# A change to a kernel

A Trainium2 kernel in raw Bass. Each change is traced through the code before it is run; then its result is given, and at the end why.

## The inputs

From the reference program:

~~~python
kernel_name = 'mk_cond_resid_d2_seqx_r8_666c73'
~~~

The reference program's inputs, by name, type and shape:

~~~text
x: float32 [128, 32, 512]
itok_B_0_31: int32 [128]
itok_B_0_23: int32 [128]
L0_cond_weights: float32 [32, 32, 32]
L0_cond_biases: float32 [32, 1, 32]
L1_cond_W: float32 [512, 512]
L1_cond_b: float32 [512]
L1_cond_lora_As: float32 [32, 512, 16]
L1_cond_lora_Bs: float32 [32, 16, 512]
~~~

## The kernel

This version passes the check below. Lines that stand in the diff are not repeated here, as marked.

~~~python
from contextlib import ExitStack
import concourse.bass as bass
from concourse import mybir
BATCH, ROWS, FEAT = 128, 32, 512
SLOTS, RANK = 32, 16
P = 128
PER_TILE = P // ROWS
TILES = BATCH // PER_TILE
CHUNKS = FEAT // P
# ... lines 10 to 15 stand in the diff
    f32r = mybir.dt.float32r
# ... lines 17 to 23 stand in the diff
        return tiles[t] if isinstance(t, int) else tiles[bass.ds(t, 1)].rearrange("a p f -> (a p) f")
    ctx = ExitStack()
    with ctx:
        def sb(name, shape, dt=fp32):
            return ctx.enter_context(nc.sbuf_tensor(name, shape, dt))
        def ps(name, shape):
            return ctx.enter_context(nc.psum_tensor(name, shape, fp32))
# ... lines 31 to 56 stand in the diff
        w_blk = [sb(f"w_blk{u}", [P, 2, P], f32r) for u in range(2)]
# ... lines 58 to 99 stand in the diff
        out_moved = [sem(f"out_moved{u}") for u in range(2)]
        def in_pairs(eng, step):
            pairs = TILES // 2
            for u in range(2):
                step(u, u, 0, TILES)
            with eng.Fori(1, pairs - 3) as pair:
                for u in range(2):
                    step(2 * pair + u, u, pair, TILES)
            for pair in range(pairs - 3, pairs):
                for u in range(2):
                    t = 2 * pair + u
                    step(t, u, pair, TILES - 1 - t)
        def is_first(pair):
            return isinstance(pair, int) and pair == 0
        def four_of(which, t, engine):
            return nc.values_load_multi_w_load_instructions(
# ... lines 116 to 140 stand in the diff
                    sp.wait_ge(x_lo_done, t - 1)
                sp.dma_start(x_raw[u][:], tile_of(x_t, t)).then_inc(x_in[u], 16)
            def take_b(t, u):
                slots = four_of(1, t, mybir.EngineType.SP)
                for j in range(PER_TILE):
# ... lines 146 to 157 stand in the diff
                    sp.wait_ge(b_done, t + 1)
                    take_b(t + 2, u)
                if left >= 5:
                    load_x(t + 5, 1 - u)
            in_pairs(sp, step)
            for u in range(2):
# ... lines 164 to 213 stand in the diff
                    act.wait_ge(b_done, t)
# ... lines 215 to 220 stand in the diff
                for j in range(PER_TILE):
                    rows = slice(ROWS * j, ROWS * (j + 1))
# ... lines 223 to 339 stand in the diff
                dve.tensor_tensor(h_m[:].rearrange("p (j a r) -> p j a r", j=PER_TILE, a=2),
                                  h.to_broadcast([P, PER_TILE, 2, RANK]),
                                  h_mask[:].rearrange("p (j a r) -> p j a r", j=PER_TILE, a=2),
# ... lines 343 to 352 stand in the diff
                dve.tensor_tensor(out_sb[u][:, 0:HALF], out_ps[u][:, 0, 0:HALF], bias1[:, 0:HALF], ALU.add)
                dve.tensor_tensor(out_sb[u][:, HALF:], out_ps[u][:, 1, o_at[u]:o_at[u] + HALF],
                                  bias1[:, HALF:], ALU.add).then_inc(out_moved[u], 1)
            in_pairs(dve, step)
        @block.tensor
# ... lines 358 to 389 stand in the diff
                pe.wait_ge(x2t_hi_done, t + 1)
                pe.wait_ge(a_done, t + 1)
                if not is_first(pair):
                    pe.wait_ge(out_moved[u], pair)
                for k in range(CHUNKS):
                    part(second_out, x2t_hi[u][:, k, :], w_cat[:, 0, k, second[u]], start=(k == 0))
                    part(second_out, x2t_hi[u][:, k, :], w_cat[:, 1, k, second[u]])
                pe.wait_ge(x2t_lo_done, t + 1)
# ... lines 398 to 407 stand in the diff
                    part(first_out, x2t_hi[u][:, k, :], w_cat[:, 0, k, 0:HALF], start=(k == 0))
                    part(first_out, x2t_hi[u][:, k, :], w_cat[:, 1, k, 0:HALF])
                for k in range(CHUNKS):
                    part(first_out, x2t_lo[u][:, k, :], w_cat[:, 0, k, 0:HALF])
                halves = [(first_out, b_t[u][:, 0:HALF]),
                          (out_ps[u][:, 1, o_at[u]:o_at[u] + HALF], b_t[u][:, HALF:])]
                pe.wait_ge(b_done, t + 1)
                pe.wait_ge(ht_hi_done, t + 1)
                for o, b in halves:
                    part(o, ht_hi[:], b)
                pe.wait_ge(ht_lo_done, t + 1)
                for o, b in halves:
                    last = part(o, ht_lo[:], b, stop=True)
                last.then_inc(out_done, 1)
            in_pairs(pe, step)
    return nc
_INS = ['x', 'itok_B_0_31', 'itok_B_0_23', 'L0_cond_weights', 'L0_cond_biases', 'L1_cond_W', 'L1_cond_b',
        'L1_cond_lora_As', 'L1_cond_lora_Bs']
def kernel(**inputs):
    import numpy as np
    import concourse.bacc as bacc
    from concourse.bass_utils import run_bass_kernel_spmd
    nc = bacc.Bacc("TRN2", target_bir_lowering=False, num_devices=1)
    arrays, args = {}, []
    for name in _INS:
        a = np.ascontiguousarray(inputs[name])
        arrays[f"in_{name}"] = a
        args.append(nc.dram_tensor(f"in_{name}", a.shape, mybir.dt.from_np(a.dtype), kind="ExternalInput").ap())
    out = nc.dram_tensor("out", (BATCH, ROWS, FEAT), mybir.dt.float32, kind="ExternalOutput").ap()
    build(nc, *args, out)
    result = run_bass_kernel_spmd(nc, [arrays], core_ids=[0])
    return result.results[0]["out"]
~~~

## The check

Each version is built for the chip and then run in the instruction-level simulator with its race detector on. The run must end, and the outputs must be finite and agree with the reference within bounds. A version can fail by a data race, a semaphore race, a deadlock, NaN or inf, wrong values, a read of memory that it has not written, or a refusal by the build. The simulator fills memory that was never written with NaN and refuses most reads of bytes that still belong to an earlier tile.

## Change 1, to the kernel above

~~~diff
--- before.py
+++ after.py
@@ -10,6 +10,7 @@
 HALF = FEAT // 2
 HCOLS = PER_TILE * RANK
 SCALING = 2.0
+PARTS = 4
 WROW = 2 * (HALF + HCOLS)
 def build(nc, x, subj, slot, w0, b0, w1, b1, lora_a, lora_b, out):
     fp32 = mybir.dt.float32
@@ -17,7 +18,6 @@
     i32 = mybir.dt.int32
     ALU = mybir.AluOpType
     AX = mybir.AxisListType
-    ACT = mybir.ActivationFunctionType
     x_t = x.rearrange("(n b) c f -> n (b c) f", b=PER_TILE)
     out_t = out.rearrange("(n b) c f -> n (b c) f", b=PER_TILE)
     def tile_of(tiles, t):
@@ -31,26 +31,21 @@
         def sem(name):
             return ctx.enter_context(nc.semaphore(name))
         index = sb("index", [1, 2, BATCH], i32)
-        subj_row = sb("subj_row", [SLOTS, BATCH], i32)
-        subj_f = sb("subj_f", [SLOTS, BATCH])
-        number = sb("number", [SLOTS, 1], i32)
-        number_f = sb("number_f", [SLOTS, 1])
-        one_hot = sb("one_hot", [SLOTS, BATCH])
-        b0_rows = sb("b0_rows", [SLOTS, P])
-        bias0 = sb("bias0", [P, TILES])
         ident = sb("ident", [P, P])
-        eye_rows = sb("eye_rows", [P, ROWS])
+        ones = sb("ones", [1, P])
+        spread = sb("spread", [ROWS, PER_TILE, ROWS])
         h_mask = sb("h_mask", [P, P])
+        lo_rows = sb("lo_rows", [P, 1])
+        b0_row = sb("b0_row", [1, SLOTS, ROWS])
+        b0_all = sb("b0_all", [P, SLOTS, ROWS])
+        b1_row = sb("b1_row", [1, FEAT])
+        bias1 = sb("bias1", [P, FEAT])
         w_nat = sb("w_nat", [P, CHUNKS, FEAT])
-        w_sum = sb("w_sum", [P, CHUNKS, FEAT])
         w_cat = sb("w_cat", [P, 2, CHUNKS, WROW], f32r)
-        bias1 = sb("bias1", [P, FEAT])
-        s_raw = sb("s_raw", [P, SLOTS, ROWS])
-        s_sum = sb("s_sum", [P, SLOTS, ROWS])
+        s_raw = sb("s_raw", [ROWS, SLOTS, ROWS])
         s_all = sb("s_all", [P, SLOTS, 2, ROWS], f32r)
         a_raw = sb("a_raw", [P, SLOTS, CHUNKS * RANK])
         a_all = sb("a_all", [P, SLOTS, 2, CHUNKS * RANK], f32r)
-        lo_rows = sb("lo_rows", [P, 1])
         x_raw = [sb(f"x_raw{u}", [P, FEAT]) for u in range(2)]
         x_hi = [sb(f"x_hi{u}", [P, FEAT], f32r) for u in range(2)]
         x_lo = [sb(f"x_lo{u}", [P, FEAT], f32r) for u in range(2)]
@@ -58,42 +53,49 @@
         b_raw = [sb(f"b_raw{u}", [P, FEAT]) for u in range(2)]
         b_mid = sb("b_mid", [P, FEAT], f32r)
         b_t = [sb(f"b_t{u}", [P, FEAT], f32r) for u in range(2)]
-        x2 = sb("x2", [P, FEAT])
         spare = sb("spare", [P, 1])
+        bias0 = [sb(f"bias0{u}", [P, 1, P]) for u in range(2)]
+        x2t = sb("x2t", [P, CHUNKS, P])
         x2t_hi = [sb(f"x2t_hi{u}", [P, CHUNKS, P], f32r) for u in range(2)]
         x2t_lo = [sb(f"x2t_lo{u}", [P, CHUNKS, P], f32r) for u in range(2)]
         h_m = sb("h_m", [P, P])
         ht_hi = sb("ht_hi", [P, P], f32r)
         ht_lo = sb("ht_lo", [P, P], f32r)
         out_sb = [sb(f"out_sb{u}", [P, FEAT]) for u in range(2)]
-        x2_ps = ps("x2_ps", [P, FEAT])
-        x2t_ps = ps("x2t_ps", [P, CHUNKS, P])
+        x2t_ps = ps("x2t_ps", [P, CHUNKS, 2, P])
         ht_ps = ps("ht_ps", [P, P])
+        b1_ps = ps("b1_ps", [P, FEAT])
         out_ps = [ps(f"out_ps{u}", [P, 2, FEAT]) for u in range(2)]
         wt_ps = [out_ps[0][:, 0, :], out_ps[0][:, 1, :], out_ps[1][:, 0, :], out_ps[1][:, 1, :]]
+        s_ps = [out_ps[1][:, n, :].rearrange("p (s d) -> p s d", s=SLOTS // 2) for n in range(2)]
+        b0_ps = x2t_ps[:].rearrange("p (n k) h d -> p n (k h d)", n=2)
         a_at = [HALF, 2 * HALF + HCOLS]
         second = [slice(HALF, 2 * HALF + HCOLS), slice(HALF + HCOLS, WROW)]
         h_at = [0, HALF]
         o_at = [HCOLS, 0]
-        index_in, subj_in, b0_in, b1_in, s_in = (sem(n) for n in (
-            "index_in", "subj_in", "b0_in", "b1_in", "s_in"))
-        a_in = [sem(f"a_in{n}") for n in range(2)]
+        subj_in, slot_in, b0_in, b1_in, s_in = (sem(n) for n in (
+            "subj_in", "slot_in", "b0_in", "b1_in", "s_in"))
+        a_in = [sem(f"a_in{n}") for n in range(PARTS)]
         w_in = [sem(f"w_in{c}") for c in range(CHUNKS)]
         x_in = [sem(f"x_in{u}") for u in range(2)]
         b_in = [sem(f"b_in{u}") for u in range(2)]
         stored = [sem(f"stored{u}") for u in range(2)]
-        consts, blanks, masks, blocks_zeroed = sem("consts"), sem("blanks"), sem("masks"), sem("blocks_zeroed")
-        as_float, one_hot_done, b0_spread, bias0_raw, bias0_done = (sem(n) for n in (
-            "as_float", "one_hot_done", "b0_spread", "bias0_raw", "bias0_done"))
-        wt_done, w_summed, w_hi_done, w_lo_done = (sem(n) for n in (
-            "wt_done", "w_summed", "w_hi_done", "w_lo_done"))
-        s_summed, s_hi_done, s_lo_done = sem("s_summed"), sem("s_hi_done"), sem("s_lo_done")
+        ident_zeroed, ident_done, ones_done, spread_done = (sem(n) for n in (
+            "ident_zeroed", "ident_done", "ones_done", "spread_done"))
+        mask_zeroed, masks_done, blocks_zeroed = sem("mask_zeroed"), sem("masks_done"), sem("blocks_zeroed")
+        s_summed, s_spread, s_hi_done, s_lo_done = (sem(n) for n in (
+            "s_summed", "s_spread", "s_hi_done", "s_lo_done"))
+        b0_spread, b0_done, b1_spread, b1_done = (sem(n) for n in (
+            "b0_spread", "b0_done", "b1_spread", "b1_done"))
+        w_summed, wt_done, w_hi_done, w_lo_done = (sem(n) for n in (
+            "w_summed", "wt_done", "w_hi_done", "w_lo_done"))
         a_hi_done, a_lo_done = sem("a_hi_done"), sem("a_lo_done")
+        bias0_done = sem("bias0_done")
         b_mid_done, b_done = sem("b_mid_done"), sem("b_done")
         x_hi_done, x_lo_done = sem("x_hi_done"), sem("x_lo_done")
         blk_done, a_done = sem("blk_done"), sem("a_done")
-        x2_done, x2_moved, x2t_done, x2t_hi_done, x2t_lo_done = (sem(n) for n in (
-            "x2_done", "x2_moved", "x2t_done", "x2t_hi_done", "x2t_lo_done"))
+        x2t_parts, x2t_summed, x2t_hi_done, x2t_lo_done = (sem(n) for n in (
+            "x2t_parts", "x2t_summed", "x2t_hi_done", "x2t_lo_done"))
         h_done, h_masked, ht_done, ht_hi_done, ht_lo_done = (sem(n) for n in (
             "h_done", "h_masked", "ht_done", "ht_hi_done", "ht_lo_done"))
         out_done = sem("out_done")
@@ -116,25 +118,24 @@
                 index[0:1, which, bass.ds(t * PER_TILE, PER_TILE)], engines=[engine],
                 min_val=0, max_val=SLOTS - 1,
                 skip_runtime_bounds_check_because="indices name one of the SLOTS")[1]
-        def half_slots(n):
-            return slice(SLOTS // 2 * n, SLOTS // 2 * (n + 1))
+        def slots_of(n, parts):
+            return slice(SLOTS // parts * n, SLOTS // parts * (n + 1))
         def w_block(part, c):
             at = P * c + (HCOLS if c >= CHUNKS // 2 else 0)
             return w_cat[:, part, :, at:at + P]
-        def w_sum_block(c):
-            return w_sum[:, :, P * c:P * (c + 1)]
+        def wt_block(c):
+            return wt_ps[c].rearrange("p (k o) -> p k o", k=CHUNKS)
         block = ctx.enter_context(nc.Block())
         @block.sync
         def _(sp):
-            sp.dma_start(index[:, 0, :], subj.rearrange("(a n) -> a n", a=1)).then_inc(index_in, 16)
-            for j in range(PER_TILE):
-                sp.dma_start(s_raw[ROWS * j:ROWS * (j + 1)], w0.rearrange("s c d -> c s d")).then_inc(s_in, 16)
-            for n in range(2):
-                sp.dma_start(a_raw[:, half_slots(n), :],
-                             lora_a[half_slots(n)].rearrange("s (p k) r -> p s (k r)", k=CHUNKS)).then_inc(a_in[n], 16)
-            sp.dma_start(index[:, 1, :], slot.rearrange("(a n) -> a n", a=1)).then_inc(index_in, 16)
+            sp.dma_start(s_raw[:], w0.rearrange("s c d -> c s d")).then_inc(s_in, 16)
+            sp.dma_start(index[:, 0, :], subj.rearrange("(a n) -> a n", a=1)).then_inc(subj_in, 16)
             for c in range(CHUNKS):
                 sp.dma_start(w_nat[:, c, :], w1[P * c:P * (c + 1), :]).then_inc(w_in[c], 16)
+            sp.dma_start(index[:, 1, :], slot.rearrange("(a n) -> a n", a=1)).then_inc(slot_in, 16)
+            for n in range(PARTS):
+                sp.dma_start(a_raw[:, slots_of(n, PARTS), :],
+                             lora_a[slots_of(n, PARTS)].rearrange("s (p k) r -> p s (k r)", k=CHUNKS)).then_inc(a_in[n], 16)
             def load_x(t, u):
                 if not isinstance(t, int) or t >= 2:
                     sp.wait_ge(x_hi_done, t - 1)
@@ -146,12 +147,11 @@
                     rows = lora_b[bass.ds(slots[j], 1)]
                     sp.dma_start(b_raw[u][32 * j:32 * j + 32, :],
                                  rows.to_broadcast([2, RANK, FEAT])).then_inc(b_in[u], 16)
-            sp.wait_ge(index_in, 32)
+            load_x(2, 0)
+            sp.wait_ge(slot_in, 16)
             take_b(0, 0)
-            load_x(2, 0)
             load_x(3, 1)
             take_b(1, 1)
-            sp.dma_start(bias1[:], b1.rearrange("(a n) -> a n", a=1).to_broadcast([P, FEAT])).then_inc(b1_in, 16)
             load_x(4, 0)
             def step(t, u, pair, left):
                 if left >= 2:
@@ -164,50 +164,55 @@
                 sp.wait_ge(stored[u], 16 * (TILES // 2))
         @block.gpsimd
         def _(pool):
-            pool.memset(ident[:], 0.0).then_inc(blanks, 1)
-            pool.wait_ge(blanks, 1)
+            pool.memset(ident[:], 0.0).then_inc(ident_zeroed, 1)
+            pool.wait_ge(ident_zeroed, 1)
             pool.affine_select(out=ident[:], in_=ident[:], compare_op=ALU.not_equal, fill=1.0, base=0,
-                               pattern=[[-1, P]], channel_multiplier=1).then_inc(consts, 1)
-            pool.iota(number[:], pattern=[[0, 1]], base=0, channel_multiplier=1).then_inc(consts, 1)
-            pool.memset(w_sum[:], 0.0).then_inc(blanks, 1)
-            pool.wait_ge(blanks, 2)
-            pool.affine_select(out=w_sum[:], in_=w_sum[:], compare_op=ALU.not_equal, fill=1.0, base=0,
-                               pattern=[[1, CHUNKS], [-1, FEAT]], channel_multiplier=CHUNKS).then_inc(consts, 1)
+                               pattern=[[-1, P]], channel_multiplier=1).then_inc(ident_done, 1)
+            pool.wait_ge(ident_done, 1)
             def lo_of_x(t, u):
                 pool.wait_ge(x_hi_done, t + 1)
                 pool.tensor_tensor(x_lo[u][:], x_raw[u][:], x_hi[u][:].bitcast(fp32), ALU.subtract).then_inc(x_lo_done, 1)
-            def place_a(t, u):
-                slots = four_of(1, t, mybir.EngineType.Pool)
+            def place_b0(t, u):
+                subjects = four_of(0, t, mybir.EngineType.Pool)
+                if not isinstance(t, int) or t >= 2:
+                    pool.wait_ge(x2t_summed, t - 1)
                 for j in range(PER_TILE):
-                    at = a_at[u] + RANK * j
-                    last = pool.tensor_copy(
-                        w_cat[:, :, :, at:at + RANK],
-                        a_all[:, bass.ds(slots[j], 1), :, :].rearrange("p a h (k r) -> p (a h) k r", k=CHUNKS))
-                last.then_inc(a_done, 1)
-            lo_of_x(0, 0)
+                    last = pool.tensor_copy(bias0[u][:, :, ROWS * j:ROWS * (j + 1)], b0_all[:, bass.ds(subjects[j], 1), :])
+                last.then_inc(bias0_done, 1)
+            def parts_of_b(t, u):
+                pool.wait_ge(b_mid_done, t + 1)
+                if not isinstance(t, int) or t >= 2:
+                    pool.wait_ge(out_done, t - 1)
+                pool.tensor_tensor(b_t[u][:], b_raw[u][:], b_mid[:].bitcast(fp32), ALU.subtract).then_inc(b_done, 1)
+            for c in range(CHUNKS):
+                if c == 1:
+                    lo_of_x(0, 0)
+                diagonal = w_nat[:, c, P * c:P * (c + 1)]
+                pool.wait_ge(w_in[c], 16)
+                pool.tensor_tensor(diagonal, diagonal, ident[:], ALU.add).then_inc(w_summed, 1)
             lo_of_x(1, 1)
+            pool.wait_ge(subj_in, 16)
+            pool.wait_ge(b0_done, 2)
+            for u in range(2):
+                place_b0(u, u)
             lo_of_x(2, 0)
-            pool.wait_ge(index_in, 32)
-            pool.wait_ge(a_hi_done, 2)
-            pool.wait_ge(a_lo_done, 2)
-            for u in range(2):
-                place_a(u, u)
+            place_b0(2, 0)
+            parts_of_b(0, 0)
             def step(t, u, pair, left):
                 if left >= 3:
                     lo_of_x(t + 3, 1 - u)
-                if left >= 2:
-                    pool.wait_ge(h_done, t + 1)
-                    place_a(t + 2, u)
+                    place_b0(t + 3, 1 - u)
+                if left >= 1:
+                    parts_of_b(t + 1, 1 - u)
             in_pairs(pool, step)
         @block.scalar
         def _(act):
-            for u in range(2):
-                act.dma_start(x_raw[u][:], x_t[u]).then_inc(x_in[u], 16)
-                if u == 0:
-                    act.dma_start(subj_row[:], subj.rearrange("(a n) -> a n", a=1).to_broadcast([SLOTS, BATCH])).then_inc(subj_in, 16)
-                    act.dma_start(b0_rows[:, 0:ROWS], b0.rearrange("s a d -> s (a d)")).then_inc(b0_in, 16)
-            act.wait_ge(masks, 2)
-            act.copy(spare[:], h_mask[:, 0:1])
+            act.dma_start(x_raw[0][:], x_t[0]).then_inc(x_in[0], 16)
+            act.dma_start(b0_row[:], b0.rearrange("s a d -> a s d")).then_inc(b0_in, 16)
+            act.dma_start(b1_row[:], b1.rearrange("(a n) -> a n", a=1)).then_inc(b1_in, 16)
+            act.dma_start(x_raw[1][:], x_t[1]).then_inc(x_in[1], 16)
+            act.wait_ge(ones_done, 1)
+            act.copy(spare[0:1, :], ones[:, 0:1])
             def mid_of_b(t, u, pair):
                 act.wait_ge(b_in[u], 16 * PER_TILE * (pair + 1))
                 if not isinstance(t, int) or t >= 1:
@@ -215,6 +220,8 @@
                 act.mul(b_mid[:], b_raw[u][:], lo_rows[:, 0:1]).then_inc(b_mid_done, 1)
             def hi_of_x(t, u, pair):
                 act.wait_ge(x_in[u], 16 * pair + 16)
+                if not isinstance(t, int) or t >= 2:
+                    act.wait_ge(x2t_parts, t - 1)
                 act.copy(x_hi[u][:], x_raw[u][:]).then_inc(x_hi_done, 1)
             def place_w(t, u):
                 subjects = four_of(0, t, mybir.EngineType.Activation)
@@ -223,117 +230,130 @@
                     last = act.copy(w_blk[u][rows, :, rows],
                                     s_all[rows, bass.ds(subjects[j], 1), :, :].rearrange("p a h d -> p (a h) d"))
                 last.then_inc(blk_done, 1)
-            def move_x2(t, u):
-                act.wait_ge(x2_done, t + 1)
-                if not isinstance(t, int) or t >= 1:
-                    act.wait_ge(x2t_done, t)
-                bias = bias0[:, t:t + 1] if isinstance(t, int) else bias0[:, bass.ds(t, 1)]
-                act.activation(x2[:], x2_ps[:], ACT.Identity, bias=bias).then_inc(x2_moved, 1)
+            def place_a(t, u):
+                slots = four_of(1, t, mybir.EngineType.Activation)
+                if not isinstance(t, int) or t >= 2:
+                    act.wait_ge(h_done, t - 1)
+                for j in range(PER_TILE):
+                    at = a_at[u] + RANK * j
+                    last = act.copy(
+                        w_cat[:, :, :, at:at + RANK],
+                        a_all[:, bass.ds(slots[j], 1), :, :].rearrange("p a h (k r) -> p (a h) k r", k=CHUNKS))
+                last.then_inc(a_done, 1)
             def hi_of_x2t(t, u):
-                act.wait_ge(x2t_done, t + 1)
-                act.copy(x2t_hi[u][:], x2t_ps[:]).then_inc(x2t_hi_done, 1)
+                act.wait_ge(x2t_summed, t + 1)
+                if not isinstance(t, int) or t >= 2:
+                    act.wait_ge(out_done, t - 1)
+                act.copy(x2t_hi[u][:], x2t[:]).then_inc(x2t_hi_done, 1)
+            def hi_of_w(c):
+                act.wait_ge(wt_done, c + 1)
+                act.copy(w_block(0, c), wt_block(c)).then_inc(w_hi_done, 1)
+            def hi_of_a(n):
+                act.wait_ge(a_in[n], 16)
+                act.copy(a_all[:, slots_of(n, PARTS), 0, :], a_raw[:, slots_of(n, PARTS), :]).then_inc(a_hi_done, 1)
             hi_of_x(0, 0, 0)
-            act.wait_ge(s_summed, 1)
-            act.copy(s_all[:, :, 0, :], s_sum[:]).then_inc(s_hi_done, 1)
+            for n in range(2):
+                act.wait_ge(s_spread, n + 1)
+                act.copy(s_all[:, slots_of(n, 2), 0, :], s_ps[n]).then_inc(s_hi_done, 1)
             hi_of_x(1, 1, 0)
+            for n in range(2):
+                act.wait_ge(b0_spread, n + 1)
+                act.copy(b0_all[:, slots_of(n, 2), :], b0_ps[:, n, :].rearrange("p (s d) -> p s d", d=ROWS)).then_inc(b0_done, 1)
             act.wait_ge(blocks_zeroed, 1)
-            act.wait_ge(index_in, 32)
-            act.wait_ge(s_hi_done, 1)
-            act.wait_ge(s_lo_done, 1)
+            act.wait_ge(subj_in, 16)
+            act.wait_ge(s_hi_done, 2)
+            act.wait_ge(s_lo_done, 2)
             for u in range(2):
                 place_w(u, u)
-            act.wait_ge(b0_in, 16)
-            for j in range(1, PER_TILE):
-                last = act.copy(b0_rows[:, ROWS * j:ROWS * (j + 1)], b0_rows[:, 0:ROWS])
-            last.then_inc(b0_spread, 1)
-            for n in range(2):
-                act.wait_ge(a_in[n], 16)
-                act.copy(a_all[:, half_slots(n), 0, :], a_raw[:, half_slots(n), :]).then_inc(a_hi_done, 1)
-            act.wait_ge(bias0_done, 1)
-            move_x2(0, 0)
+            for c in range(CHUNKS):
+                hi_of_w(c)
             hi_of_x(2, 0, 1)
             place_w(2, 0)
-            for c in range(CHUNKS):
-                act.wait_ge(w_summed, c + 1)
-                act.copy(w_block(0, c), w_sum_block(c)).then_inc(w_hi_done, 1)
+            hi_of_a(0)
             hi_of_x2t(0, 0)
-            move_x2(1, 1)
+            hi_of_a(1)
+            hi_of_a(2)
+            act.wait_ge(b1_spread, 1)
+            act.copy(bias1[:], b1_ps[:]).then_inc(b1_done, 1)
+            hi_of_a(3)
+            act.wait_ge(masks_done, 2)
             mid_of_b(0, 0, 0)
+            act.wait_ge(slot_in, 16)
+            act.wait_ge(a_hi_done, PARTS)
+            act.wait_ge(a_lo_done, PARTS)
+            for u in range(2):
+                place_a(u, u)
             def store(t, u, pair):
                 act.wait_ge(out_moved[u], pair + 1)
                 act.dma_start(tile_of(out_t, t), out_sb[u][:]).then_inc(stored[u], 16)
             def step(t, u, pair, left):
+                if left >= 3:
+                    hi_of_x(t + 3, 1 - u, pair + 1 + u)
+                if left >= 1:
+                    mid_of_b(t + 1, 1 - u, pair + u)
                 if not isinstance(t, int) or t >= 1:
                     store(t - 1, 1 - u, pair - 1 + u)
                 if left >= 1:
                     hi_of_x2t(t + 1, 1 - u)
                 act.wait_ge(ht_done, t + 1)
                 act.copy(ht_hi[:], ht_ps[:]).then_inc(ht_hi_done, 1)
+                if left >= 3:
+                    place_w(t + 3, 1 - u)
                 if left >= 2:
-                    move_x2(t + 2, u)
-                if left >= 1:
-                    mid_of_b(t + 1, 1 - u, pair + u)
-                if left >= 3:
-                    hi_of_x(t + 3, 1 - u, pair + 1 + u)
-                    place_w(t + 3, 1 - u)
+                    place_a(t + 2, u)
             in_pairs(act, step)
             store(TILES - 1, 1, TILES // 2 - 1)
         @block.vector
         def _(dve):
+            dve.memset(ones[:], 1.0).then_inc(ones_done, 1)
             for u in range(2):
                 last = dve.memset(w_blk[u][:].bitcast(fp32), 0.0)
             last.then_inc(blocks_zeroed, 1)
-            dve.memset(h_mask[:], 0.0).then_inc(masks, 1)
-            dve.wait_ge(masks, 1)
+            dve.memset(h_mask[:], 0.0).then_inc(mask_zeroed, 1)
+            dve.wait_ge(mask_zeroed, 1)
             for j in range(PER_TILE):
                 rows = slice(ROWS * j, ROWS * (j + 1))
                 last = dve.memset(h_mask[rows, rows], SCALING)
-            last.then_inc(masks, 1)
-            dve.wait_ge(consts, 1)
-            dve.reduce_sum(eye_rows[:], ident[:].rearrange("p (j d) -> p d j", j=PER_TILE), axis=AX.X).then_inc(masks, 1)
+            last.then_inc(masks_done, 1)
+            dve.wait_ge(ident_done, 1)
+            eye = ident[0:ROWS, 0:ROWS].rearrange("p (a d) -> p a d", a=1)
+            dve.tensor_copy(spread[:], eye.to_broadcast([ROWS, PER_TILE, ROWS])).then_inc(spread_done, 1)
             dve.reduce_sum(lo_rows[:], ident[:].rearrange("p (j d) -> p j d", j=PER_TILE)[:, :, RANK:],
-                           axis=AX.XY).then_inc(masks, 1)
-            dve.wait_ge(masks, 4)
-            dve.wait_ge(s_in, 16 * PER_TILE)
-            dve.tensor_tensor(s_sum[:], s_raw[:],
-                              eye_rows[:].rearrange("p (a d) -> p a d", a=1).to_broadcast([P, SLOTS, ROWS]),
-                              ALU.add).then_inc(s_summed, 1)
-            dve.wait_ge(s_hi_done, 1)
-            dve.tensor_tensor(s_all[:, :, 1, :], s_sum[:], s_all[:, :, 0, :].bitcast(fp32), ALU.subtract).then_inc(s_lo_done, 1)
-            dve.wait_ge(subj_in, 16)
-            dve.tensor_copy(subj_f[:], subj_row[:]).then_inc(as_float, 1)
-            dve.wait_ge(consts, 2)
-            dve.tensor_copy(number_f[:], number[:]).then_inc(as_float, 1)
-            dve.wait_ge(as_float, 2)
-            dve.tensor_scalar(one_hot[:], subj_f[:], number_f[:, 0:1], None, ALU.is_equal).then_inc(one_hot_done, 1)
-            dve.wait_ge(bias0_raw, 1)
-            for j in range(PER_TILE):
-                rows = slice(ROWS * j, ROWS * (j + 1))
-                last = dve.tensor_copy(bias0[rows, :], x2t_ps[rows, 0, :].rearrange("p (t j) -> p j t", j=PER_TILE)[:, j, :])
-            last.then_inc(bias0_done, 1)
-            for n in range(2):
-                slots = half_slots(n)
+                           axis=AX.XY).then_inc(masks_done, 1)
+            dve.wait_ge(s_in, 16)
+            for n in range(2):
+                slots = s_raw[:, slots_of(n, 2), :]
+                dve.tensor_tensor(slots, slots, eye.to_broadcast([ROWS, SLOTS // 2, ROWS]), ALU.add).then_inc(s_summed, 1)
+            for n in range(2):
+                dve.wait_ge(s_hi_done, n + 1)
+                dve.tensor_tensor(s_all[:, slots_of(n, 2), 1, :], s_ps[n], s_all[:, slots_of(n, 2), 0, :].bitcast(fp32),
+                                  ALU.subtract).then_inc(s_lo_done, 1)
+            def lo_of_w(c):
+                dve.wait_ge(w_hi_done, c + 1)
+                dve.tensor_tensor(w_block(1, c), wt_block(c), w_block(0, c).bitcast(fp32),
+                                  ALU.subtract).then_inc(w_lo_done, 1)
+            def lo_of_a(n):
+                slots = slots_of(n, PARTS)
                 dve.wait_ge(a_hi_done, n + 1)
                 dve.tensor_tensor(a_all[:, slots, 1, :], a_raw[:, slots, :], a_all[:, slots, 0, :].bitcast(fp32),
                                   ALU.subtract).then_inc(a_lo_done, 1)
-            dve.wait_ge(consts, 3)
-            for c in range(CHUNKS):
-                dve.wait_ge(wt_done, c + 1)
-                dve.tensor_tensor(w_sum_block(c), wt_ps[c].rearrange("p (k o) -> p k o", k=CHUNKS), w_sum_block(c),
-                                  ALU.add).then_inc(w_summed, 1)
-            for c in range(CHUNKS):
-                dve.wait_ge(w_hi_done, c + 1)
-                dve.tensor_tensor(w_block(1, c), w_sum_block(c), w_block(0, c).bitcast(fp32),
-                                  ALU.subtract).then_inc(w_lo_done, 1)
+            def sum_x2t(t, u):
+                dve.wait_ge(x2t_parts, t + 1)
+                dve.wait_ge(bias0_done, t + 1)
+                dve.tensor_tensor(x2t[:], x2t_ps[:, :, 1, :], bias0[u][:].to_broadcast([P, CHUNKS, P]), ALU.add)
+                dve.tensor_tensor(x2t[:], x2t_ps[:, :, 0, :], x2t[:], ALU.add).then_inc(x2t_summed, 1)
             def lo_of_x2t(t, u):
                 dve.wait_ge(x2t_hi_done, t + 1)
-                dve.tensor_tensor(x2t_lo[u][:], x2t_ps[:], x2t_hi[u][:].bitcast(fp32), ALU.subtract).then_inc(x2t_lo_done, 1)
+                dve.tensor_tensor(x2t_lo[u][:], x2t[:], x2t_hi[u][:].bitcast(fp32), ALU.subtract).then_inc(x2t_lo_done, 1)
+            sum_x2t(0, 0)
+            for c in range(CHUNKS):
+                lo_of_w(c)
+            lo_of_a(0)
             lo_of_x2t(0, 0)
-            def parts_of_b(t, u):
-                dve.wait_ge(b_mid_done, t + 1)
-                dve.tensor_tensor(b_t[u][:], b_raw[u][:], b_mid[:].bitcast(fp32), ALU.subtract).then_inc(b_done, 1)
-            parts_of_b(0, 0)
-            dve.wait_ge(b1_in, 16)
+            sum_x2t(1, 1)
+            for n in range(1, PARTS):
+                lo_of_a(n)
+            dve.wait_ge(b1_done, 1)
             def step(t, u, pair, left):
                 dve.wait_ge(h_done, t + 1)
                 h = out_ps[u][:, 1, h_at[u]:h_at[u] + HCOLS].rearrange("p (j a r) -> p j a r", j=PER_TILE, a=1)
@@ -343,10 +363,10 @@
                                   ALU.mult).then_inc(h_masked, 1)
                 if left >= 1:
                     lo_of_x2t(t + 1, 1 - u)
+                if left >= 2:
+                    sum_x2t(t + 2, u)
                 dve.wait_ge(ht_hi_done, t + 1)
                 dve.tensor_tensor(ht_lo[:], ht_ps[:], ht_hi[:].bitcast(fp32), ALU.subtract).then_inc(ht_lo_done, 1)
-                if left >= 1:
-                    parts_of_b(t + 1, 1 - u)
                 dve.wait_ge(out_done, t + 1)
                 if not is_first(pair):
                     dve.wait_ge(stored[u], 16 * pair)
@@ -358,32 +378,42 @@
         def _(pe):
             def part(out_, left, right, start=False, stop=False):
                 return pe.matmul(out_, left, right, start=start, stop=stop, skip_group_check=True)
-            def to_x2(t, u):
+            def to_x2t(t, u):
                 pe.wait_ge(blk_done, t + 1)
                 if not isinstance(t, int) or t >= 1:
-                    pe.wait_ge(x2_moved, t)
-                pe.wait_ge(x_hi_done, t + 1)
-                part(x2_ps[:], w_blk[u][:, 0, :], x_hi[u][:], start=True)
-                part(x2_ps[:], w_blk[u][:, 1, :], x_hi[u][:])
-                pe.wait_ge(x_lo_done, t + 1)
-                part(x2_ps[:], w_blk[u][:, 0, :], x_lo[u][:], stop=True).then_inc(x2_done, 1)
-            def turn_x2(t):
-                pe.wait_ge(x2_moved, t + 1)
-                for k in range(CHUNKS):
-                    last = pe.transpose(x2t_ps[:, k, :], x2[:].rearrange("p (f k) -> p k f", k=CHUNKS)[:, k, :], ident[:])
-                last.then_inc(x2t_done, 1)
-            pe.wait_ge(one_hot_done, 1)
-            pe.wait_ge(b0_spread, 1)
-            pe.matmul(x2t_ps[:, 0, :], b0_rows[:], one_hot[:], start=True, stop=True).then_inc(bias0_raw, 1)
-            to_x2(0, 0)
-            for c in range(CHUNKS):
-                pe.wait_ge(w_in[c], 16)
+                    pe.wait_ge(x2t_summed, t)
+                for n, (x_part, is_there) in enumerate(((x_hi[u], x_hi_done), (x_lo[u], x_lo_done))):
+                    pe.wait_ge(is_there, t + 1)
+                    for k in range(CHUNKS):
+                        last = part(x2t_ps[:, k, :, :], x_part[:].rearrange("p (f k) -> p k f", k=CHUNKS)[:, k, :],
+                                    w_blk[u][:], start=(n == 0), stop=(n == 1))
+                last.then_inc(x2t_parts, 1)
+            def turn_w(c):
+                pe.wait_ge(w_summed, c + 1)
                 for k in range(CHUNKS):
                     last = pe.transpose(wt_ps[c][:, P * k:P * (k + 1)],
                                         w_nat[:, c, :].rearrange("p (f k) -> p k f", k=CHUNKS)[:, k, :], ident[:])
                 last.then_inc(wt_done, 1)
-            turn_x2(0)
-            to_x2(1, 1)
+            pe.wait_ge(spread_done, 1)
+            for n in range(2):
+                pe.wait_ge(s_summed, n + 1)
+                pe.matmul(s_ps[n], spread[:].rearrange("c j d -> c (j d)"), s_raw[:, slots_of(n, 2), :],
+                          start=True, stop=True).then_inc(s_spread, 1)
+            pe.wait_ge(ones_done, 1)
+            pe.wait_ge(b0_in, 16)
+            for n in range(2):
+                pe.matmul(b0_ps[:, n, :], ones[:], b0_row[:, slots_of(n, 2), :].rearrange("a s d -> a (s d)"),
+                          start=True, stop=True).then_inc(b0_spread, 1)
+            pe.wait_ge(b1_in, 16)
+            pe.matmul(b1_ps[:], ones[:], b1_row[:], start=True, stop=True).then_inc(b1_spread, 1)
+            turn_w(0)
+            turn_w(1)
+            pe.wait_ge(b0_done, 2)
+            to_x2t(0, 0)
+            pe.wait_ge(s_lo_done, 2)
+            turn_w(2)
+            turn_w(3)
+            to_x2t(1, 1)
             pe.wait_ge(w_lo_done, CHUNKS)
             def step(t, u, pair, left):
                 first_out, second_out = out_ps[u][:, 0, 0:HALF], out_ps[u][:, 1, 0:HALF + HCOLS]
@@ -398,10 +428,8 @@
                 for k in range(CHUNKS):
                     last = part(second_out, x2t_lo[u][:, k, :], w_cat[:, 0, k, second[u]])
                 last.then_inc(h_done, 1)
-                if left >= 1:
-                    turn_x2(t + 1)
                 if left >= 2:
-                    to_x2(t + 2, u)
+                    to_x2t(t + 2, u)
                 pe.wait_ge(h_masked, t + 1)
                 pe.transpose(ht_ps[:], h_m[:], ident[:]).then_inc(ht_done, 1)
                 for k in range(CHUNKS):
~~~

### Trace

1. The hunks in order.
- Constants: `PARTS = 4` is added and the alias `ACT` is removed.
- SBUF: the one-hot buffers, `w_sum`, `s_sum` and `x2` go. `ones`, `spread`, `b0_row`, `b0_all`, `b1_row`, `bias0[u]` and `x2t` come. `s_raw` shrinks to 32 partitions.
- PSUM: `x2_ps` goes, `x2t_ps` becomes `[P, CHUNKS, 2, P]`, and `b1_ps`, `s_ps` and `b0_ps` are new.
- Semaphores: `x2t_parts`, `x2t_summed`, the `b0`/`b1` set, `slot_in` and others.
- SP: new load order, with `index_in` split into `subj_in` and `slot_in`.
- Pool: adds the identity to `w_nat`, and takes over `place_b0` and `parts_of_b`.
- Act: copies of the spread s, b0 and b1, plus `place_w`, `place_a`, `hi_of_x2t`.
- DVE: `sum_x2t`, and `lo_of_w` straight from PSUM.
- PE: `to_x2t` replaces `to_x2` and `turn_x2`, plus spreading matmuls by `spread` and `ones`.

2. PSUM space. `x2t_ps` is 4·2·128·4 = 4096 bytes, two banks. `ht_ps` takes one if padded to a bank, `b1_ps` one, and `out_ps` two each, four together. The sum is 8 banks of 8, so it fits exactly if every tensor begins a bank. The raw allocator's padding is not shown. With tight packing the use is smaller.

3. Removed names. The only printed use of `ACT` was in `move_x2`, which is removed. `w_sum_block` is replaced by `wt_block`. `index_in`, `consts`, `blanks` and `masks` have no remaining waits in the printed new lines. This closes.

4. Start-up of s. Pool zeroes `ident`, waits `ident_zeroed` >= 1, selects, and increments `ident_done`. DVE waits `ident_done` >= 1 and copies `spread`. PE waits `spread_done` >= 1 and `s_summed` >= n+1, then contracts over 32 partitions into `s_ps[n]`, 16·32 = 512 columns each. Act copies hi after `s_spread` n+1. DVE subtracts after `s_hi_done` n+1. Does `turn_w(2)`, which writes `out_ps[1][:, 0, :]`, overwrite `s_ps[0]` too early? `pe.wait_ge(s_lo_done, 2)` stands before it, and each lo follows its hi. That closes it.

5. b0. `b0_ps[:, n, :]` is 512 columns over `x2t_ps[:, 2n:2n+2]`, the same bytes as the later x2t. Act reads them and increments `b0_done`; PE waits `b0_done` >= 2 before `to_x2t(0, 0)`. Pool waits `b0_done` >= 2 before reading `b0_all`, an SBUF buffer, which is legal for Pool. `bias1` is written by Act after `b1_spread`, and DVE waits `b1_done` >= 1.

6. Deadlock in the prologue? Pool's `lo_of_x(0, 0)` needs `x_hi_done` 1, Act's first `hi_of_x` copy. SP's `load_x(2, 0)` needs `x_hi_done` 1 and `x_lo_done` 1, both reachable. PE `to_x2t(0,0)` needs `blk_done` 1; Act's `place_w` needs `s_lo_done` 2, which DVE gives without any wait on x2t. DVE `sum_x2t(0,0)` needs `x2t_parts` 1 and `bias0_done` 1; Pool reaches `place_b0` after `lo_of_x(1, 1)` and `b0_done`. PE `to_x2t(1,1)` needs `x2t_summed` 1. Act's `hi_of_w(3)` needs `wt_done` 4, which PE gives before `to_x2t(1, 1)`. No cycle appears.

7. Deadlock in the loop? At t = 0, Act's `hi_of_x(3,1)` needs `x2t_parts` 2, from the prologue, and `mid_of_b(1,1)` needs `b_done` 1, from Pool's prologue `parts_of_b(0, 0)`. At t = 5, `hi_of_x(8)` needs `x2t_parts` 7, which is `to_x2t(6)` in PE step 4, and that needs `x2t_summed` 6, which is `sum_x2t(5)` in DVE step 3. At t = 31 nothing ahead is called, since left = 0. All of these lead backwards, so the order is free of cycles.

8. `sum_x2t`, two adjacent DVE instructions:
`dve.tensor_tensor(x2t[:], x2t_ps[:, :, 1, :], bias0[u][:].to_broadcast(...), ALU.add)`
`dve.tensor_tensor(x2t[:], x2t_ps[:, :, 0, :], x2t[:], ALU.add).then_inc(x2t_summed, 1)`
Each has one PSUM input and one SBUF input, which the operand rule permits. The first writes 512 fp32 per partition into `x2t`. The second reads those same bytes and overwrites them. Is there anything between them that orders write before read?

9. The first instruction carries no `then_inc`, and no `dve.wait_ge` stands between. The waits `x2t_parts` and `bias0_done` are both before the first. The only remaining candidate is program order on the Vector queue. The Trainium skill's VectorE page says the pipeline flush after each op does not make a read-after-write on the same engine safe: without a semaphore the next op read the writer's last columns stale. So queue order does not close this; it is a read-after-write and a write-after-write that nothing orders. It occurs first at `sum_x2t(0, 0)` and then for every tile.

10. Does the rest of the kernel treat its own engine as unordered? DVE's `memset(h_mask)` is followed by `dve.wait_ge(mask_zeroed, 1)` before the block memsets. Pool waits `ident_zeroed` on itself. Act waits `s_hi_done` 2 and `a_hi_done` PARTS, both its own increments. The pair in `sum_x2t` is the exception. The two adds into `out_sb[u]` write disjoint halves and are no parallel to it.

11. `to_x2t` and the written bits. For n = 0, k = 0..3 each matmul has `start=True` and writes 256 fp32 columns, 1024 bytes, so k = 0 and 1 share a bank, as do 2 and 3 (if `x2t_ps` starts on a bank). The Trainium skill's PSUM page states that a starting matmul clears the bits of the whole 2 KiB bank. By hand: k=0 sets columns 0-255; k=1 clears all 512 bits and sets 256-511. At n = 1, k=0 has `start=False` and finds its bits clear, so it overwrites: the `x_hi` product is lost and only the small `x_lo` product stays. k=1 finds its bits set and adds. The same happens for k = 2 against k = 3. `skip_group_check=True` silences the group check.

12. Effect of step 11: x2t for half of the feature chunks is almost only bias. The values are finite and far off, visible in the final comparison on every schedule.

13. Other places. `x_hi[u]` reuse: `hi_of_x(t)` waits `x2t_parts` t-1, whose increment sits on the last x_lo matmul of tile t-2, so both x parts are read. `bias0[u]` reuse waits `x2t_summed` t-1, tile t-2's sum. `x2t` is rewritten by `sum_x2t(t+2)` after `lo_of_x2t(t+1)`, which waited for Act's hi copy. `b_mid` is guarded by `b_done`. `place_a(t+2)` waits `h_done` t+1, after the readers of those columns. None adds a finding.

14. Weighing. Two faults stand. The unordered pair of step 9 is met at the first tile, while the race detector is on, and rests on no timing. The lost `x_hi` product of step 11 shows only when outputs are compared at the end. The build offers no evident refusal and no wait cycle was found. The forecast is a data race on `x2t` between the two Vector adds, with wrong values as the runner-up.

Verdict before the run: it fails with a data race (chance of passing: 5 in 100).

### Result

The version failed with a data race.

~~~text
RaceCondition: Single-core race (core 0)
READ(x2t) without proper synchronization with prior op WRITE(x2t) which is DVE instruction #15, but this READ is only synchronized with DVE instructions through #14.
Prior Instruction I-1975 : DVE TensorTensor wait:S[bias0_done]>=1 out=[dt.float32@x2t_set:[[512, 128], [1, 512]]] in=[dt.float32@x2t_ps_set+128:[[1024, 128], [256, 4], [1, 128]], dt.float32@bias00_set:[[128, 128], [0, 4], [1, 128]]] op=AluOpType.add 
Current Instruction I-1976 : DVE TensorTensor out=[dt.float32@x2t_set:[[512, 128], [1, 512]]] in=[dt.float32@x2t_ps_set:[[1024, 128], [256, 4], [1, 128]], dt.float32@x2t_set:[[512, 128], [1, 512]]] op=AluOpType.add  update:S[x2t_summed]++1
~~~

## Trying a fix

Steps 8 and 9 found this: I-1975 is the first add in `sum_x2t`, DVE instruction #15, and I-1976 the second, synchronized only through #14. The repair needs a completion count between them; step 11's overlapping groups are mended too, as is the unordered rewrite of `x2t` after `lo_of_x2t`.

~~~diff
--- before.py
+++ after.py
@@ -91,5 +91,5 @@
             "w_summed", "wt_done", "w_hi_done", "w_lo_done"))
         a_hi_done, a_lo_done = sem("a_hi_done"), sem("a_lo_done")
-        bias0_done = sem("bias0_done")
+        bias0_done, x2t_biased = sem("bias0_done"), sem("x2t_biased")
         b_mid_done, b_done = sem("b_mid_done"), sem("b_done")
         x_hi_done, x_lo_done = sem("x_hi_done"), sem("x_lo_done")
@@ -341,5 +341,9 @@
                 dve.wait_ge(x2t_parts, t + 1)
                 dve.wait_ge(bias0_done, t + 1)
-                dve.tensor_tensor(x2t[:], x2t_ps[:, :, 1, :], bias0[u][:].to_broadcast([P, CHUNKS, P]), ALU.add)
+                if not isinstance(t, int) or t >= 1:
+                    dve.wait_ge(x2t_lo_done, t)
+                dve.tensor_tensor(x2t[:], x2t_ps[:, :, 1, :], bias0[u][:].to_broadcast([P, CHUNKS, P]),
+                                  ALU.add).then_inc(x2t_biased, 1)
+                dve.wait_ge(x2t_biased, t + 1)
                 dve.tensor_tensor(x2t[:], x2t_ps[:, :, 0, :], x2t[:], ALU.add).then_inc(x2t_summed, 1)
             def lo_of_x2t(t, u):
@@ -383,7 +387,8 @@
                 if not isinstance(t, int) or t >= 1:
                     pe.wait_ge(x2t_summed, t)
-                for n, (x_part, is_there) in enumerate(((x_hi[u], x_hi_done), (x_lo[u], x_lo_done))):
-                    pe.wait_ge(is_there, t + 1)
-                    for k in range(CHUNKS):
+                pe.wait_ge(x_hi_done, t + 1)
+                pe.wait_ge(x_lo_done, t + 1)
+                for k in range(CHUNKS):
+                    for n, x_part in enumerate((x_hi[u], x_lo[u])):
                         last = part(x2t_ps[:, k, :, :], x_part[:].rearrange("p (f k) -> p k f", k=CHUNKS)[:, k, :],
                                     w_blk[u][:], start=(n == 0), stop=(n == 1))
~~~

`x2t_biased` rises once per tile, so waiting for t + 1 orders the two adds. `x2t_lo_done` reaches t from a DVE instruction issued earlier, so that wait cannot deadlock. Each chunk now finishes its hi and lo products before the next start clears the shared bank's bits, and the data stays. The lo wait needs no later matmul of the tile. Residual risks are PSUM space and a fault beyond the first tile, both judged small. Chance of passing: 86 in 100.

The patched version passed the check.

The run confirms that `x2t_biased`, the `x2t_lo_done` wait and the chunk-by-chunk order pass together; no hunk was tested alone, and the patched version was not run on a chip. The patch cures the race by making the second add wait for the first. It gives up issuing the `x_hi` products before `x_lo_done` arrives. Its `x_hi_done` wait orders nothing more, since `x_lo_done` already follows `x_hi_done`.

## Why change 1 failed

Queue order on the Vector engine does not make a read-after-write safe; the Trainium skill's VectorE page gives that rule. Before the change nothing in this place needed it: `move_x2` added the bias in one Scalar `activation`, and `x2_moved` carried the result to the Tensor engine.

The second rule is the PSUM page's: a starting matmul clears the written bits of its whole bank in the quadrants it writes. Earlier, `x2_ps` held one group with one start.

On a chip. The chip would be exposed too: the page measured stale reads on trn2 between two consecutive Vector ops with no semaphore. This exact pair on a chip is not run.

The trace in hindsight. The forecast was right. Step 9 decided it.

Step 10 is false in "The pair in `sum_x2t` is the exception". `lo_of_x2t` reads `x2t` and the next `sum_x2t` overwrites it with no wait on `x2t_lo_done`, so there is at least one more unwaited pair. Step 13 closed that reuse without such a wait; the patched version adds it. Whether the checker would object there is not run.

Step 11's second fault is real by the PSUM page, though its outcome is not run. The patched version does not have it: each chunk's `x_hi` and `x_lo` products are both done before the next chunk's start clears the bits, and a clear leaves the data. Step 2 rested on allocator padding not shown; the build's success settles that the space fits.

To carry over. When one instruction is replaced by two Vector instructions that pass a value through SBUF, check that the second waits for a count that the completion of the first one, or of a later Vector compute instruction before the second, raises, directly or through another engine, or that an explicit drain stands between them. When a matmul output shrinks so that two share a PSUM bank and quadrants, check that only the first issued there has `start=True` and that the groups use disjoint columns, or that each group is finished before the next one starts, or that the region is zeroed first and no matmul there has `start=True`.
